# Cross-attention with positional bias and a butterfly-weight GELU feed-forward layer

A Trainium2 kernel in raw Bass, and a series of changes to it. Each change is traced through the code, then its result is given.

The kernel handles 32 batches as eight groups of four. The first block pipelines the groups through `project`, `value`, `maxima` and `attend` stages: TensorE multiplies, ScalarE takes high parts out of PSUM, VectorE takes low parts, and GpSimd splits maxima and computes `rstd` for the norms. In the last three steps TensorE, ScalarE and VectorE also build dense feed-forward weights: the down and up mixes, 24 each, form a first product in one of two `mix_tmp` slots and let VectorE add the second product to it. The second block runs the GELU feed-forward per group on those weights and stores the result. Order between engines inside a block rests on explicit semaphore counts such as `mix_first`, `mix_out`, `t_high` or `t_free`.

## The inputs

The reference program's inputs, by name, type and shape:

~~~text
x: float32 [32, 128, 256]
ctx_1024: float32 [32, 128, 256]
itok_BxS_8_8191: int32 [32, 128]
itok_BxS2_1_8191: int32 [32, 128]
mask_BxSxS2_if1: int32 [32, 128, 128]
L0_xattn_W_q: float32 [256, 256]
L0_xattn_W_k: float32 [256, 256]
L0_xattn_W_v: float32 [256, 256]
L0_xattn_W_o: float32 [256, 256]
L0_ffn_W_exp: float32 [256, 1024]
L0_ffn_b_exp: float32 [1024]
L0_ffn_up_weights: float32 [10, 512, 2, 2]
L0_ffn_up_bias: float32 [1024]
L0_ffn_down_weights: float32 [10, 512, 2, 2]
L0_ffn_W_con: float32 [1024, 256]
L0_ffn_b_con: float32 [256]
L0_ffn_down_bias: float32 [256]
~~~

## The kernel

This version passes the check below. Parts that the changes do not touch are left out, as marked.

~~~python
from collections import namedtuple
from functools import partial
from contextlib import ExitStack
import concourse.bass as bass
from concourse import mybir
ALU = mybir.AluOpType
ACT = mybir.ActivationFunctionType
AX_X = mybir.AxisListType.X
F32 = mybir.dt.float32
F32R = mybir.dt.float32r
BF16 = mybir.dt.bfloat16
I32 = mybir.dt.int32
P = 128
BATCHES = 32
DM = 256
KD = DM // P
HEADS, HD = 16, 16
HID = 1024
HC = HID // P
GB = 4
G = BATCHES // GB
GT = GB * P
BLOCK_STAGES = 7
MIX_STAGES = 3
PARTS = 3
HH = 8
VW = 32
EPS = 1e-5
MASKED = -(2.0 ** 100)
SCORE_ROWS = 6 * HD + 2 * PARTS
SCORE_ROWS_M = SCORE_ROWS + PARTS
HID_BUFS = 4
LAG = 2
MIX_TMP = 2
STACK_DMAS = 8
FACTOR_AT = [HC * (2 ** (k + 1) - 2) for k in range(BLOCK_STAGES)]
FACTOR_N = HC * (2 ** (BLOCK_STAGES + 1) - 2)
MIX_UP = [(k, blk * 2 * s + sub, blk * 2 * s + sub + s, blk * s + sub)
          for k, s in enumerate((1, 2, 4)) for blk in range(HC // (2 * s)) for sub in range(s)]
MIX_DOWN = [x for k in (2, 1, 0) for x in MIX_UP if x[0] == k]
def build(nc, x, ctx_t, masks, pos, slopes, w_attn, w_exp_t, w_con, up_bias, out_bias,
          up_factors, down_factors, up_mix, down_mix, ones, out):
    part_scr = nc.dram_tensor("part_scr", (2, 2, PARTS, DM, GT), BF16).ap()
    pos_scr = nc.dram_tensor("pos_scr", (2, PARTS, P, GT), BF16).ap()
    max_scr = nc.dram_tensor("max_scr", (GB, PARTS * HEADS, P), BF16).ap()
    with ExitStack() as stack:
        def sb(name, shape, dt=F32):
            return stack.enter_context(nc.sbuf_tensor(name, shape, dt))
        def sem(name):
            return stack.enter_context(nc.semaphore(name))
        def region(name, *lives):
            tensors, size = [], 0
            for n, life in enumerate(lives):
                words = 0
                with ExitStack() as at_start:
                    for m, (shape, dt) in enumerate(life):
                        tensors.append(at_start.enter_context(nc.sbuf_tensor(f"{name}_{n}_{m}", [P, *shape], dt)))
# ... lines 58 to 119 left out
        psum = stack.enter_context(nc.psum_tensor("psum", [P, 8, 512], F32))
# ... lines 121 to 127 left out
        factors_in = sem("factors_in")
        waits_passed = sem("waits_passed")
        x_in = [sem(f"x_in{r}") for r in range(2)]
        ctx_in = sem("ctx_in")
        mask_in = sem("mask_in")
        ident_ready = sem("ident_ready")
        ones_ready = sem("ones_ready")
        ones_in = [sem(f"ones_in{r}") for r in range(2)]
        w_high = sem("w_high")
        w_split = sem("w_split")
        pos_val, pos_hi, pos_rest, pos_mid, pos_split = (sem(f"pos_{n}") for n in ("val", "hi", "rest", "mid", "split"))
        pos_stored = sem("pos_stored")
        grow = sem("grow")
        pre_full = sem("pre_full")
        pre_free = sem("pre_free")
        mix_first = sem("mix_first")
        mix_out = sem("mix_out")
        made_full = sem("made_full")
        made_high = sem("made_high")
        made_free = sem("made_free")
        bias_ready = sem("bias_ready")
        stats_done, var_done, eps_done, rstd_done, xn_done = (
            sem(f"{n}_done") for n in ("stats", "var", "eps", "rstd", "xn"))
        bank_full = [[sem(f"bank_full{s}{c}") for c in range(2)] for s in range(2)]
        bank_free = [[sem(f"bank_free{s}{c}") for c in range(2)] for s in range(2)]
        pair_full = [sem(f"pair_full{c}") for c in range(2)]
        pair_free = [sem(f"pair_free{c}") for c in range(2)]
        turn_full = sem("turn_full")
        turn_free = sem("turn_free")
        pv_full = sem("pv_full")
        pv_free = sem("pv_free")
# ... lines 159 to 183 left out
        FIRST_STEP, LOOP_STEP, LOOP_TURNS, LAST_STEP = -2, 1, 2, G
        BUTTERFLIES = {G - 2: "down mixes", G - 1: "up mixes", G: "products"}
        def stages(step):
            return [g if 0 <= g < G else None for g in (step, step - 1, step + 2, step + 1)]
        SCORE_T = [("exp", 1, 2 * GB), ("max", 0, 0), ("turn_x", 2, 1), ("query", 2, 1)]
        SCORE = [("max", 0, 2 * GB), ("value", 3, 1), ("output", 1, 1)]
        PAIR = [("key", 3, 1), ("attn", 1, 1)]
# ... lines 191 to 218 left out
        def wait(eng, s, value):
            if not (isinstance(value, int) and value <= 0):
                eng.wait_ge(s, value)
        def wait_apart(eng, s, value):
            if isinstance(value, int):
                wait(eng, s, value)
            else:
                eng.wait_ge(s, value)
                eng.sem_inc(waits_passed, 1)
        def groups(first, turn=0):
            return [None if g is None else Group(g + 2 * turn, g, turn) for g in stages(first)]
        def opening(step):
            for j in range(FIRST_STEP, 0):
                step(None, *groups(j))
        def pipeline(eng, step, begin=0):
            for j in range(begin, LOOP_STEP):
                step(None, *groups(j))
            with eng.Fori(0, LOOP_TURNS) as turn:
                step(None, *groups(LOOP_STEP, turn))
                step(None, *groups(LOOP_STEP + 1, turn))
            for j in range(LOOP_STEP + 2 * LOOP_TURNS, LAST_STEP + 1):
                step(BUTTERFLIES.get(j), *groups(j))
# ... lines 241 to 251 left out
        def norm_apply(dve, g, n, batches=range(GB)):
            xg = x_all[:, bass.ds(GB * g, GB), :]
            if batches[0] == 0:
                dve.wait_ge(rstd_done, n + 1)
            for b in batches:
                last = nc.vector.tensor_scalar(xn[:, b, :], xg[:, b, :], mean_var[:, b, 0:1], rstd[:, b:b + 1],
                                               ALU.subtract, ALU.mult)
                if b == GB - 1:
                    last.then_inc(xn_done, 1)
        def norm_rstd(pool, n):
            wait_apart(pool, var_done, n + 1)
            nc.gpsimd.tensor_scalar(var_eps[:, :], mean_var[:, :, 1], EPS, None, ALU.add).then_inc(eps_done, 1)
            wait_apart(pool, eps_done, n + 1)
            nc.gpsimd.tensor_tensor(rstd[:, :], var_eps[:, :], neg_half[:, :], ALU.pow).then_inc(rstd_done, 1)
        T = [psum[:, c, :] for c in range(2)]
        def turn_ffn_tokens(pe, g):
            pe.wait_ge(xn_done, g + 1 + G)
            for c in range(2):
                wait(pe, t_free[c], g)
                for b in range(GB):
                    last = nc.tensor.transpose(T[c][:, b * P:(b + 1) * P], xn[:, b, c * P:(c + 1) * P], ident[:, :])
                last.then_inc(t_full[c], 1)
        def take_ffn_tokens(act, g):
            for c in range(2):
                act.wait_ge(t_full[c], g + 1)
                nc.scalar.activation(xh[:, c, :], T[c], ACT.Copy).then_inc(t_high, 1)
        def split_ffn_tokens(dve, g):
            for c in range(2):
                dve.wait_ge(t_high, 2 * g + c + 1)
                nc.vector.tensor_tensor(xl[:, c, :], T[c], xh[:, c, :].bitcast(F32), ALU.subtract)\
                    .then_inc(t_free[c], 1)
        def mixes():
            for d, (bufs, plan) in ((1, ([mix_spare[:, :, 0:DM], down_a], MIX_DOWN)), (0, ([mix_spare, wet], MIX_UP))):
                for n, (k, a, b, pair) in enumerate(plan):
                    src, dst = bufs[n // 4 % 2], bufs[1 - n // 4 % 2]
                    w = mixw[d][:, k, pair, :]
                    wa0, wb0, wa1, wb1 = (0, 1, 2, 3) if d == 0 else (0, 2, 1, 3)
                    yield src, dst, a, b, a, w[:, wa0:wa0 + 1], w[:, wb0:wb0 + 1]
                    yield src, dst, a, b, b, w[:, wa1:wa1 + 1], w[:, wb1:wb1 + 1]
        PRODUCT_TURNS = (0, 1, 3, 4, 6)
        all_mixes = list(enumerate(mixes()))
        N_MIX = len(all_mixes) // 2
        STAGE_MIX = N_MIX // MIX_STAGES
        DOWN_MIX_TURNS = (0, 0, 0, 0, 4, 9, 14, 19, 24)
        def mix_turn(butterfly, i):
            if butterfly == "down mixes":
                return all_mixes[DOWN_MIX_TURNS[i]:DOWN_MIX_TURNS[i + 1]]
            if butterfly == "up mixes":
                return all_mixes[N_MIX + 3 * i:N_MIX + 3 * (i + 1)]
            return []
        def mix_source_ready(eng, n):
            if n == 0:
                eng.wait_ge(small_in, 48)
                eng.wait_ge(wc_in, 16)
                eng.wait_ge(parts_done, 4 * G)
            elif n == N_MIX:
                eng.wait_ge(pre_free, HC // 2)
            elif n % STAGE_MIX == 0:
                eng.wait_ge(mix_out, n)
        last_block = (BLOCK_STAGES - 1) % 2
        SLOT = [psum[:, 0:2, :], psum[:, 2:4, :]]
        PV, TURN = psum[:, 4, :], psum[:, 5, :]
        PAIR_BANK = [psum[:, 6, :], psum[:, 7, :]]
        HALF_TOKENS = [slice(0, GT // 2), slice(GT // 2, GT)]
        flat = "p a b -> p (a b)"
        made_pieces = [(w1h[:, k, :], w1l[:, k, :]) for k in range(KD)]
        made_pieces += [(blocks[1 - last_block].rearrange(flat), None)]
        made_pieces += [tuple(w[:, c:c + HC // 2, :].rearrange(flat) for w in (w2h, w2l)) for c in (0, HC // 2)]
        def use(s, name, g):
            return at(slot_table[s], name, g)
        def max_use(g, i):
            return (i % 2, use(i % 2, "max", g) + i // 2) if g.start == 0 else (1, use(1, "max", g) + i)
        def bank_is_full(eng, s, name, g, c):
            eng.wait_ge(bank_full[s][c], use(s, name, g) + 1)
        def round_of(g):
            return g.start // 2 + g.turn
        with nc.Block() as block:
            @block.sync
            def _(sp):
                def load_x(g, n_round):
                    sp.dma_start(x_all[:, bass.ds(GB * g, GB), :],
                                 x[bass.ds(GB * g, GB)].rearrange("b p n -> p b n")).then_inc(x_in[n_round], 16)
                def load_ctx(g):
                    sp.dma_start(ctx_raw[:], ctx_t[bass.ds(g, 1)].rearrange("g p k n -> p (g k) n"))\
                        .then_inc(ctx_in, 16)
# ... lines 337 to 342 left out
                def store_max(g, b):
                    wait_apart(sp, turn_free, turn_at("rows", g, b) + 1)
                    sp.dma_start(max_scr[b], max_rows[:, b, :]).then_inc(max_stored[b], 16)
                def load_max(g, b):
                    wait_apart(sp, max_stored[b], 16 * (g.n + 1))
                    sp.dma_start(q_stack[g.start % 2][SCORE_ROWS:SCORE_ROWS_M, :, b * P:(b + 1) * P],
                                 max_scr[b].rearrange("(a h) n -> a h n", a=PARTS)).then_inc(max_in[b], 16)
                def load_stacks(g, attend, half):
# ... lines 351 to 362 left out
                    for side, st, pieces in ((0, q_stack[r], [(0, 0, 3), (3, 0, 2), (5, 0, 1)]),
                                             (1, k_stack[r], [(0, 0, 3), (3, 1, 2), (5, 2, 1)])):
                        scr = part_scr[r, side].rearrange("a (i h) n -> (a i) h n", h=HEADS)
                        for row, part, n in pieces:
                            if side == 0 or n == 1:
                                src = scr[HD * part:HD * (part + n), :, tok]
                            else:
                                src = scr[None, HD * part:HD * (part + 1), :, tok].to_broadcast([n, HD, HEADS, GT // 2])
                            sp.dma_start(st[HD * row:HD * (row + n), :, tok], src).then_inc(stack_in[r][half], 16)
                        row = 6 * HD + (PARTS if side == 0 else 0)
                        sp.dma_start(st[row:row + PARTS, :, tok], pos_scr[side][:, bass.ds(HEADS * g.n, HEADS), tok])\
                            .then_inc(stack_in[r][half], 16)
                def step(butterfly, maxima, attend, project, value):
                    if attend:
                        store_max(attend, GB - 1)
                    def with_max(store=None, load=None):
                        if maxima and store is not None:
                            store_max(maxima, store)
                        if maxima and load is not None:
                            load_max(maxima, load)
                    if project and project.start + 1 < G:
                        load_x(project.n + 1, (project.start + 1) % 2)
                    if attend:
                        load_max(attend, GB - 1)
                    if value and value.start == G - 1:
                        sp.wait_ge(bank_full[0][1], use(0, "query", value) + 1)
                        sp.dma_start(mix_spare[:, :, 0:DM], w_con).then_inc(wc_in, 16)
                    if value:
                        store_parts(value, (2, 3))
                    if butterfly == "down mixes":
                        sp.wait_ge(parts_stored[1], 32 * G)
                        sp.dma_start(factors[:], up_factors).then_inc(factors_in, 16)
                        sp.dma_start(wet[:], w_exp_t).then_inc(wet_in, 16)
                    with_max(store=0)
                    if value:
                        load_stacks(value, attend, 0)
                    with_max(load=0)
                    with_max(store=1)
                    if value:
                        load_stacks(value, attend, 1)
                    with_max(load=1)
                    with_max(store=2)
                    g = project
                    if g:
                        wait_apart(sp, mask_ready, g.n)
                        sp.dma_start(mask_raw[:].rearrange("p s b n -> p (s b) n"),
                                     masks[bass.ds(g.n, 1)].rearrange("g p s b n -> p (g s b) n"))\
                            .then_inc(mask_in, 16)
                    with_max(load=2)
                    if g and g.start + 1 < G:
                        for half in range(2):
                            wait_apart(sp, ctx_split[half], g.n + 1)
                        load_ctx(g.n + 1)
                    if project and project.start == 0:
                        sp.wait_ge(pos_split, 1)
                        for side in range(2):
                            sp.dma_start(pos_scr[side].rearrange("a p n -> p a n"), posp[:, side]).then_inc(pos_stored, 16)
                    if g:
                        r = g.start % 2
                        for half in range(2):
                            wait_apart(sp, stack_in[r][half], 16 * STACK_DMAS * round_of(g))
                        store_parts(g, (0, 1))
                    if butterfly == "down mixes":
                        sp.wait_ge(grow, BLOCK_STAGES - 1)
                        sp.dma_start(factors[:], down_factors).then_inc(factors_in, 16)
                def load_ones(r):
                    for t, a, b in ((q_stack[r], 6 * HD, 6 * HD + PARTS), (k_stack[r], 6 * HD + PARTS, SCORE_ROWS_M)):
                        sp.dma_start(t[a:b].rearrange("p h n -> p (h n)"), ones[0:b - a, :]).then_inc(ones_in[r], 16)
# ... lines 431 to 436 left out
                for t, src in ((slope, slopes), (outb, out_bias)):
                    sp.dma_start(t[:], src).then_inc(pos_in, 16)
                sp.dma_start(all_masks.rearrange("p (g b n) -> p g (b n)", g=G, n=P),
                             masks[:, :, 0].rearrange("g p b n -> p g (b n)")).then_inc(all_masks_in, 16)
                for t, src in ((mixw[0], up_mix), (mixw[1], down_mix), (upb, up_bias)):
                    sp.dma_start(t[:], src).then_inc(small_in, 16)
                load_ones(0)
                opening(step)
# ... lines 445 to 452 left out
            def _(pool):
                nc.gpsimd.memset(neg_half[:, :], -0.5).then_inc(ident_ready, 1)
                nc.gpsimd.memset(ident[:, :], 0.0).then_inc(ident_ready, 1)
                pool.wait_ge(ident_ready, 2)
                nc.gpsimd.affine_select(out=ident[:, :], in_=ident[:, :], compare_op=ALU.not_equal, fill=1.0,
                                        base=0, pattern=[[-1, P]], channel_multiplier=1).then_inc(ident_ready, 1)
                pool.wait_ge(ident_ready, 3)
                nc.gpsimd.tensor_copy(ident_bf[:, :], ident[:, :]).then_inc(ident_ready, 1)
                def third_parts(g, pieces):
                    for n in pieces:
                        wait_apart(pool, part2_done, 4 * g.n + n + 1)
                        nc.gpsimd.tensor_tensor(parts[:, n, 2], rest[:, n % 2], parts[:, n, 1], ALU.subtract)\
                            .then_inc(parts_done, 1)
                def split_max(g, b):
                    n = 4 * g.n + b + 1
                    nm, t = neg_max[:, b, :], m_tmp[:, b]
                    wait_apart(pool, bank_free[1][1], max_use(g, 2 * b + 1)[1] + 1)
                    nc.gpsimd.tensor_scalar(t[:, 0], nm, 2.0 ** 40, None, ALU.mult).then_inc(m_over, 1)
                    wait_apart(pool, m_over, n)
                    nc.gpsimd.tensor_scalar(t[:, 1], t[:, 0], 0.0, None, ALU.mult).then_inc(m_zero, 1)
                    wait_apart(pool, m_zero, n)
                    nc.gpsimd.tensor_tensor(t[:, 2], nm, t[:, 1], ALU.add).then_inc(m_safe, 1)
                    wait_apart(pool, m_safe, n)
                    nc.gpsimd.tensor_copy(m_parts[:, b, 0], t[:, 2]).then_inc(m_hi, 1)
                    wait_apart(pool, m_hi, n)
                    nc.gpsimd.tensor_tensor(t[:, 3], t[:, 2], m_parts[:, b, 0], ALU.subtract).then_inc(m_rest, 1)
                    wait_apart(pool, m_rest, n)
                    nc.gpsimd.tensor_copy(m_parts[:, b, 1], t[:, 3]).then_inc(m_mid, 1)
                    wait_apart(pool, m_mid, n)
                    nc.gpsimd.tensor_tensor(m_parts[:, b, 2], t[:, 3], m_parts[:, b, 1], ALU.subtract)\
                        .then_inc(m_split, 1)
                def step(butterfly, maxima, attend, project, value):
                    if project and not maxima:
                        norm_rstd(pool, project.n)
                    for b in range(GB):
                        if maxima:
                            split_max(maxima, b)
                        if value and b == 0:
                            third_parts(value, (2,))
                        if project and maxima and b == 0:
                            norm_rstd(pool, project.n)
                        if value and b == 0:
                            third_parts(value, (3,))
                    if butterfly == "products":
                        norm_rstd(pool, G)
                    if project and project.start == 0:
                        for r in range(2):
                            nc.gpsimd.memset(values[r][:], 1.0).then_inc(ones_ready, 1)
                    if project:
                        wait_apart(pool, ctx_high, 2 * project.n + 1)
                        nc.gpsimd.tensor_tensor(cl[:, 0], ctx_raw[:, 0], ch[:, 0].bitcast(F32), ALU.subtract)\
                            .then_inc(ctx_split[0], 1)
                        third_parts(project, (0, 1))
                opening(step)
                pipeline(pool, step)
            @block.scalar
            def _(act):
                def exp(g, i):
                    for q in range(2):
# ... lines 512 to 516 left out
                def take_heads(g, b):
                    act.wait_ge(pv_full, 8 * g.n + 2 * b + 2)
                    if b >= 2:
                        act.wait_ge(turn_full, turn_at("heads", g, b - 2) + 1)
                    nc.scalar.activation(heads_t[b % 2][:], PV, ACT.Copy).then_inc(pv_free, 1)
                def take_rows(g, b):
                    act.wait_ge(turn_full, turn_at("rows", g, b) + 1)
                    nc.scalar.activation(max_rows[:, b, :], TURN.bitcast(BF16)[0:PARTS * HEADS, 0:P],
                                         ACT.Copy).then_inc(turn_free, 1)
                def take_values(g, c):
                    bank_is_full(act, 1, "value", g, c)
                    nc.scalar.activation(values[g.start % 2][:, 2 * c:2 * c + 2, :, 0:HD],
                                         SLOT[1][:, c, :].rearrange("p (b h d) -> p b h d", b=2, h=HEADS),
                                         ACT.Copy).then_inc(bank_free[1][c], 1)
                def first_part(g, n):
                    if n % 2 == 0:
# ... lines 533 to 538 left out
                    nc.scalar.activation(parts[:, n, 0], src, ACT.Copy,
                                         scale=HD ** -0.5 if n < 2 else 1.0).then_inc(part1_done, 1)
                def second_part(g, n):
                    if n < 2:
# ... lines 543 to 545 left out
                    act.wait_ge(s, count + 1)
                    nc.scalar.activation(parts[:, n, 1], rest[:, n % 2], ACT.Copy).then_inc(part2_done, 1)
                def take_blocks(n):
                    if n == 0:
                        act.wait_ge(mix_out, N_MIX)
                    act.wait_ge(pre_full, n + 1)
                    nc.scalar.activation(mix_spare[:, 2 * n:2 * n + 2, :], SLOT[0][:, :, 0:DM + 1], ACT.Copy)\
                        .then_inc(pre_free, 1)
                def take_product(n):
                    act.wait_ge(made_full, n + 1)
                    nc.scalar.activation(made_pieces[n][0], SLOT[1].rearrange("p a n -> p (a n)"), ACT.Copy)\
                        .then_inc(made_high, 1)
                for w in range(4):
                    act.wait_ge(wa_in[w], 16)
                    nc.scalar.activation(w_high_part[w][:], wa[:, w], ACT.Copy).then_inc(w_high, 1)
                def step(butterfly, maxima, attend, project, value):
                    if project and project.start == 1:
                        act.wait_ge(all_masks_in, 16)
                        nc.scalar.activation(mask_squares, all_masks, ACT.Square).then_inc(squares_done, 1)
                    for i in range(2 * GB):
                        if attend:
                            exp(attend, i)
                        if attend and i == 0:
                            take_rows(attend, GB - 1)
                        if attend and i >= 2 and i % 2 == 0:
                            take_heads(attend, i // 2 - 1)
                        if value and i < 2:
                            first_part(value, 2 + i)
                        if value and 2 <= i < 4:
                            second_part(value, i)
                        if maxima and i in (4, 6):
                            take_rows(maxima, i // 2 - 2)
                        for n, (src, dst, a, b, o, wfirst, wsecond) in mix_turn(butterfly, i):
                            mix_source_ready(act, n)
                            if n >= MIX_TMP:
                                act.wait_ge(mix_out, n - MIX_TMP + 1)
                            nc.scalar.activation(mix_tmp[:, n % MIX_TMP, 0:src.shape[2]], src[:, a, :], ACT.Copy,
                                                 scale=wfirst).then_inc(mix_first, 1)
                        if butterfly == "products" and i in PRODUCT_TURNS:
                            take_product(PRODUCT_TURNS.index(i))
                    if attend:
                        take_heads(attend, GB - 1)
                    if project:
                        for c in range(2):
                            bank_is_full(act, 0, "turn_x", project, c)
                            nc.scalar.activation(xh[:, c, :], SLOT[0][:, c, :], ACT.Copy).then_inc(x_high, 1)
                    if maxima:
                        take_rows(maxima, 2)
                    if value:
                        if value.start < 2:
                            act.wait_ge(ones_ready, 2)
                        take_values(value, 0)
                    if butterfly == "down mixes":
# ... lines 599 to 603 left out
                    if attend:
                        for c in range(2):
                            act.wait_ge(pair_full[c], at(pair_table, "attn", attend) + 1)
                            nc.scalar.activation(ah[:, c, :], PAIR_BANK[c], ACT.Copy).then_inc(a_high, 1)
                    if butterfly == "products":
                        take_ffn_tokens(act, 0)
                    if project:
                        act.wait_ge(ctx_in, 16 * (project.n + 1))
                        for c in range(2):
                            nc.scalar.activation(ch[:, c], ctx_raw[:, c], ACT.Copy).then_inc(ctx_high, 1)
                    if butterfly == "down mixes":
                        take_blocks(2)
# ... lines 616 to 624 left out
            def _(dve):
# ... lines 626 to 634 left out
                def normalise(g, b):
# ... lines 636 to 642 left out
                    nc.vector.tensor_tensor(attn[:, b].rearrange("p (h d) -> p h d", d=HD), turned[:, :, 0:HD],
                                            recip[:, b % 2][:, :, None].to_broadcast([P, HEADS, HD]),
                                            ALU.mult).then_inc(turn_free, 1)
                def make_rest(g, n):
                    dve.wait_ge(part1_done, 4 * g.n + n + 1)
# ... lines 648 to 674 left out
                def split_weight(w):
                    dve.wait_ge(w_high, w + 1)
                    nc.vector.tensor_tensor(w_low_part[w][:], wa[:, w], w_high_part[w][:].bitcast(F32), ALU.subtract)\
                        .then_inc(w_split, 1)
                def split_positions():
                    dve.wait_ge(pos_in, 48)
                    for side in range(2):
                        nc.vector.tensor_scalar(posf[:, side], posi[:, side], slope[:, side:side + 1], None,
                                                ALU.mult).then_inc(pos_val, 1)
                    dve.wait_ge(pos_val, 2)
                    nc.vector.tensor_copy(posp[:, :, 0], posf[:]).then_inc(pos_hi, 1)
                    dve.wait_ge(pos_hi, 1)
                    nc.vector.tensor_tensor(posr[:], posf[:], posp[:, :, 0], ALU.subtract).then_inc(pos_rest, 1)
                    dve.wait_ge(pos_rest, 1)
                    nc.vector.tensor_copy(posp[:, :, 1], posr[:]).then_inc(pos_mid, 1)
                    dve.wait_ge(pos_mid, 1)
                    nc.vector.tensor_tensor(bias_sum[:], outb[:, 0], outb[:, 1], ALU.add).then_inc(bias_ready, 1)
                    nc.vector.tensor_tensor(posp[:, :, 2], posr[:], posp[:, :, 1], ALU.subtract).then_inc(pos_split, 1)
                def step(butterfly, maxima, attend, project, value):
                    if project:
                        dve.wait_ge(x_in[project.start % 2], 16 * (round_of(project) + 1))
                    for i in range(2 * GB):
# ... lines 697 to 701 left out
                            make_rest(value, i + 1)
                        if attend and i >= 3 and i % 2:
                            normalise(attend, (i - 3) // 2)
                        if project and maxima and i < 2:
                            norm_stats(project.n, range(2 * i, 2 * i + 2))
                        if project and i == (2 if maxima else 0):
                            if not maxima:
                                norm_stats(project.n, range(GB))
                            norm_measure(dve, project.n)
                            if project.start == 0:
                                split_weight(0)
                        if project and maxima and i in (4, 5):
                            norm_apply(dve, project.n, project.n, range(2 * i - 8, 2 * i - 6))
                        for n, (src, dst, a, b, o, wfirst, wsecond) in mix_turn(butterfly, i):
                            mix_source_ready(dve, n)
                            dve.wait_ge(mix_first, n + 1)
                            nc.vector.scalar_tensor_tensor(dst[:, o, :], src[:, b, :], wsecond,
                                                           mix_tmp[:, n % MIX_TMP, 0:src.shape[2]], ALU.mult,
                                                           ALU.add).then_inc(mix_out, 1)
                        if butterfly == "down mixes":
                            for k in {6: (1, 2, 3), 7: (4, 5)}.get(i, ()):
                                grow_blocks(0, k)
                        if butterfly == "products" and i == 0:
                            dve.wait_ge(mix_out, 2 * N_MIX)
                            nc.vector.tensor_tensor(hid_bias[:], wet[:, :, DM], upb[:], ALU.add).then_inc(bias_ready, 1)
                        if butterfly == "products" and i - 1 in PRODUCT_TURNS and i != 4:
                            split_product_low(PRODUCT_TURNS.index(i - 1))
                        if butterfly == "products" and i == 2:
                            norm_stats(0, range(GB))
                            norm_measure(dve, G)
                        if butterfly == "products" and i == 6:
# ... lines 733 to 735 left out
                    if project:
                        if project.start == 0:
                            split_weight(1)
                        for c in range(2):
                            dve.wait_ge(x_high, 2 * project.n + c + 1)
                            nc.vector.tensor_tensor(xl[:, c, :], SLOT[0][:, c, :], xh[:, c, :].bitcast(F32),
                                                    ALU.subtract).then_inc(bank_free[0][c], 1)
                    if attend:
                        normalise(attend, GB - 1)
                    if attend:
                        for c in range(2):
                            dve.wait_ge(a_high, 2 * attend.n + c + 1)
                            nc.vector.tensor_tensor(al[:, c, :], PAIR_BANK[c], ah[:, c, :].bitcast(F32),
                                                    ALU.subtract).then_inc(pair_free[c], 1)
                    if butterfly == "products":
                        split_ffn_tokens(dve, 0)
# ... lines 752 to 763 left out
                    if value:
                        dve.wait_ge(mask_in, 16 * (value.n + 1))
                        nc.vector.tensor_scalar(mask_add[value.start % 2][:], mask_raw[:], 0.0, MASKED,
                                                ALU.is_equal, ALU.mult).then_inc(mask_ready, 1)
                    if project:
                        for n in range(2):
# ... lines 770 to 779 left out
                dve.wait_ge(least_found, 1)
                nc.vector.tensor_scalar(row_masked[:], row_least[:], 0.0, None, ALU.is_equal).then_inc(rows_found, 1)
                dve.wait_ge(masked_full, 1)
                nc.vector.tensor_scalar(masked[:], TURN[:, 0:GB], -2.0, None, ALU.mult).then_inc(masked_ready, 1)
                pipeline(dve, step)
            @block.tensor
            def _(pe):
# ... lines 787 to 838 left out
                def turn_others(maxima, attend, i):
                    if maxima and i in (4, 6, 8):
                        turn_max(maxima, i // 2 - 2)
                    if attend and i in (4, 6, 8, 10):
                        turn_attn(attend, i // 2 - 2)
                def split_product(dst, pairs, first_in_bank):
                    terms = [(l, r_) for (lh, ll), (rh, rl) in pairs for l, r_ in ((lh, rh), (ll, rh), (lh, rl))]
                    for i, (l, r_) in enumerate(terms):
# ... lines 847 to 849 left out
                def tokens_product(name, g, c, a_h, a_l, w):
# ... lines 851 to 858 left out
                    last.then_inc(bank_full[1][c], 1)
                def projection(dst, m, w, a_h, a_l):
                    cols = slice(m * P, (m + 1) * P)
                    return split_product(dst, [((w_high_part[w][:, k, cols], w_low_part[w][:, k, cols]), (a_h[:, k, :], a_l[:, k, :]))
                                               for k in range(KD)], True)
# ... lines 864 to 882 left out
                def make_product(g, n):
                    if n == 0:
                        pe.wait_ge(bank_free[1][1], use(1, "output", g))
                        pe.wait_ge(mix_out, 2 * N_MIX)
                    elif n == 3:
                        pe.wait_ge(made_high, 3)
# ... lines 889 to 905 left out
                def step(with_masks, butterfly, maxima, attend, project, value):
# ... lines 907 to 957 left out
                    if project:
# ... lines 959 to 962 left out
                        for m in range(2):
                            projection(SLOT[0][:, m, :], m, 0, xh, xl).then_inc(bank_full[0][m], 1)
                    if butterfly == "down mixes":
                        exp_blocks(attend, 2)
# ... lines 967 to 971 left out
                        for c in range(2):
                            tokens_product("output", attend, c, ah, al, 3)
                    if butterfly == "down mixes":
                        exp_blocks(attend, 3)
                opening(partial(step, True))
                pe.wait_ge(rows_found, 1)
                nc.tensor.matmul(TURN[:, 0:GB], row_masked[:, 0:1].to_broadcast([P, P]), neg_half[:, :],
                                 start=True, stop=True).then_inc(masked_full, 1)
                step(True, None, *groups(0))
                pe.wait_ge(masked_ready, 1)
                any_masked = pe.value_load(masked[0:1, 0:1], min_val=0, max_val=P)
                with pe.If(any_masked > 0):
                    pipeline(pe, partial(step, True), 1)
                with pe.Else():
                    pipeline(pe, partial(step, False), 1)
        HB = [psum[:, i, :] for i in (2, 3, 6, 7)]
        Y = [psum[:, 4 + c, :] for c in range(2)]
        with nc.Block() as block:
            @block.sync
            def _(sp):
                with sp.Fori(0, G) as g:
                    wait_apart(sp, y_done, 2 * g + 2)
                    sp.dma_start(out[bass.ds(GB * g, GB)].rearrange("b p n -> p b n"), y_out[:]).then_inc(stored, 16)
                sp.wait_ge(stored, 16 * G)
            @block.gpsimd
            def _(pool):
                def residual(g):
                    wait_apart(pool, stored, 16 * g)
                    nc.gpsimd.tensor_tensor(x_res[:], x_all[:, bass.ds(GB * g, GB), :],
                                            bias_sum[:, None, :].to_broadcast([P, GB, DM]), ALU.add)\
                        .then_inc(res_ready, 1)
                residual(0)
                with pool.Fori(1, G) as g:
                    norm_rstd(pool, g + G)
                    residual(g)
            @block.scalar
            def _(act):
                def hidden(g):
                    for c in range(HC):
                        act.wait_ge(h_full, 8 * g + c + 1)
                        buf = c % HID_BUFS
                        if c >= HID_BUFS:
                            act.wait_ge(ffn_used, 8 * g + c - HID_BUFS + 1)
                        nc.scalar.activation(gf[:, buf], HB[buf], ACT.Gelu, bias=hid_bias[:, c:c + 1])
                        nc.scalar.activation(gh[:, buf], HB[buf], ACT.Gelu, bias=hid_bias[:, c:c + 1])\
                            .then_inc(g_done, 1)
                with act.Fori(0, G - 1) as g:
                    hidden(g)
                    take_ffn_tokens(act, g + 1)
                hidden(G - 1)
            @block.vector
            def _(dve):
                def hidden(g, chunks):
                    for c in chunks:
                        dve.wait_ge(g_done, 8 * g + c + 1)
                        buf = c % HID_BUFS
                        nc.vector.tensor_tensor(gl[:, buf], gf[:, buf], gh[:, buf].bitcast(F32), ALU.subtract)\
                            .then_inc(g_split, 1)
                def finish(g):
                    dve.wait_ge(res_ready, g + 1)
                    dve.wait_ge(ffn_used, 8 * g + 8)
                    for c in range(2):
                        nc.vector.tensor_tensor(y_out[:, 2 * c:2 * c + 2].rearrange("p b n -> p (b n)"), Y[c],
                                                x_res[:, 2 * c:2 * c + 2].rearrange("p b n -> p (b n)"), ALU.add)\
                            .then_inc(y_done, 1)
                with dve.Fori(0, G - 1) as g:
                    hidden(g, range(2))
                    norm_stats(g + 1, range(GB))
                    norm_measure(dve, g + 1 + G)
                    hidden(g, range(2, 5))
                    norm_apply(dve, g + 1, g + 1 + G)
                    hidden(g, range(5, HC))
                    split_ffn_tokens(dve, g + 1)
                    finish(g)
                hidden(G - 1, range(HC))
                finish(G - 1)
            @block.tensor
            def _(pe):
                def up(g, c):
                    if c >= HID_BUFS:
                        pe.wait_ge(g_done, 8 * g + c - HID_BUFS + 1)
                    n = 0
                    cols = slice(c * P, (c + 1) * P)
                    for k in range(KD):
                        for w, t in ((w1h, xh), (w1l, xh), (w1h, xl)):
                            last = nc.tensor.matmul(HB[c % HID_BUFS], w[:, k, cols], t[:, k, :], start=(n == 0),
                                                    stop=(n == 5))
                            n += 1
                    last.then_inc(h_full, 1)
                def down(g, c):
                    pe.wait_ge(g_split, 8 * g + c + 1)
                    for b in range(GB):
                        tok = slice(b * P, (b + 1) * P)
                        for i, (t, w) in enumerate(((gh, w2h), (gl, w2h), (gh, w2l))):
                            last = nc.tensor.matmul(Y[b // 2][:, (b % 2) * DM:(b % 2 + 1) * DM], t[:, c % HID_BUFS, tok],
                                                    w[:, c, :], start=(c == 0 and i == 0 and b % 2 == 0),
                                                    stop=(c == HC - 1 and i == 2), skip_group_check=True)
                    last.then_inc(ffn_used, 1)
                def group_ffn(g, ahead):
                    for c in range(2):
                        pe.wait_ge(t_free[c], g + 1)
                    for c in range(HC):
                        up(g, c)
                        if c >= LAG and c < HC - 1:
                            down(g, c - LAG)
                    if ahead:
                        turn_ffn_tokens(pe, g + 1)
                    for c in range(HC - 1 - LAG, HC):
                        down(g, c)
                with pe.Fori(0, G - 1) as g:
                    group_ffn(g, True)
                group_ffn(G - 1, False)
def _mix_weights(w, np):
    out = np.empty((P, MIX_STAGES, HC // 2, 4), w.dtype)
    for k, _, _, pair in MIX_UP:
        out[:, k, pair] = w[BLOCK_STAGES + k, pair * P:(pair + 1) * P].reshape(P, 4)
    return out
# ... lines 1089 to 1098 left out
def kernel(x, ctx_1024, itok_BxS_8_8191, itok_BxS2_1_8191, mask_BxSxS2_if1, L0_xattn_W_q, L0_xattn_W_k,
# ... lines 1100 to 1104 left out
    def arr(a):
        return np.asarray(a)
# ... lines 1107 to 1110 left out
    def by_chunk(a):
        return a.reshape(-1, P, a.shape[-1]).transpose(1, 0, 2)
    def side_order(w):
        return w.T.reshape(DM, HEADS, HD).transpose(0, 2, 1).reshape(DM, DM)
    weights = [side_order(arr(L0_xattn_W_q)), side_order(arr(L0_xattn_W_k)), arr(L0_xattn_W_v).T, arr(L0_xattn_W_o).T]
    arrays = {
# ... lines 1117 to 1120 left out
        "slopes": np.tile(np.stack([-slope, slope], 1), (G, 1)),
# ... lines 1122 to 1134 left out
    args = [nc.dram_tensor(f"in_{n}", a.shape, mybir.dt.from_np(a.dtype), kind="ExternalInput").ap()
            for n, a in arrays.items()]
    args.append(nc.dram_tensor("out_x", (BATCHES, P, DM), F32, kind="ExternalOutput").ap())
# ... lines 1138 to 1141 left out
~~~

## The check

Each version is built for the chip and then run in the instruction-level simulator with its race detector on. The run must end, and the outputs must be finite and agree with the reference within bounds. A version can fail by a data race (a PSUM bank conflict among them), a semaphore race, a deadlock, NaN or inf, wrong values, a read of memory that it has not written, or a refusal by the build. The simulator fills memory that was never written with NaN and refuses most reads of bytes that still belong to an earlier tile.

## Change 1, to the kernel above

~~~diff
--- before.py
+++ after.py
@@ -140,7 +140,7 @@
         grow = sem("grow")
         pre_full = sem("pre_full")
         pre_free = sem("pre_free")
-        mix_first = sem("mix_first")
+        mix_first = [sem(f"mix_first{r}") for r in range(2)]
         mix_out = sem("mix_out")
         made_full = sem("made_full")
         made_high = sem("made_high")
@@ -299,6 +299,8 @@
             if butterfly == "up mixes":
                 return all_mixes[N_MIX + 3 * i:N_MIX + 3 * (i + 1)]
             return []
+        def pool_multiplies(n):
+            return n % 2 == 1 and n >= N_MIX
         def mix_source_ready(eng, n):
             if n == 0:
                 eng.wait_ge(small_in, 48)
@@ -481,10 +483,19 @@
                     wait_apart(pool, m_mid, n)
                     nc.gpsimd.tensor_tensor(m_parts[:, b, 2], t[:, 3], m_parts[:, b, 1], ALU.subtract)\
                         .then_inc(m_split, 1)
+                def first_products(butterfly, i):
+                    for n, (src, _, a, _, _, wfirst, _) in mix_turn(butterfly, i):
+                        if pool_multiplies(n):
+                            mix_source_ready(pool, n - 1)
+                            if n >= MIX_TMP:
+                                pool.wait_ge(mix_out, n - MIX_TMP + 1)
+                            nc.gpsimd.tensor_scalar(mix_tmp[:, n % MIX_TMP, 0:src.shape[2]], src[:, a, :], wfirst,
+                                                    None, ALU.mult).then_inc(mix_first[n % MIX_TMP], 1)
                 def step(butterfly, maxima, attend, project, value):
                     if project and not maxima:
                         norm_rstd(pool, project.n)
                     for b in range(GB):
+                        first_products(butterfly, 2 * b)
                         if maxima:
                             split_max(maxima, b)
                         if value and b == 0:
@@ -493,6 +504,7 @@
                             norm_rstd(pool, project.n)
                         if value and b == 0:
                             third_parts(value, (3,))
+                        first_products(butterfly, 2 * b + 1)
                     if butterfly == "products":
                         norm_rstd(pool, G)
                     if project and project.start == 0:
@@ -576,11 +588,13 @@
                         if maxima and i in (4, 6):
                             take_rows(maxima, i // 2 - 2)
                         for n, (src, dst, a, b, o, wfirst, wsecond) in mix_turn(butterfly, i):
+                            if pool_multiplies(n):
+                                continue
                             mix_source_ready(act, n)
                             if n >= MIX_TMP:
                                 act.wait_ge(mix_out, n - MIX_TMP + 1)
                             nc.scalar.activation(mix_tmp[:, n % MIX_TMP, 0:src.shape[2]], src[:, a, :], ACT.Copy,
-                                                 scale=wfirst).then_inc(mix_first, 1)
+                                                 scale=wfirst).then_inc(mix_first[n % MIX_TMP], 1)
                         if butterfly == "products" and i in PRODUCT_TURNS:
                             take_product(PRODUCT_TURNS.index(i))
                     if attend:
@@ -714,7 +728,7 @@
                             norm_apply(dve, project.n, project.n, range(2 * i - 8, 2 * i - 6))
                         for n, (src, dst, a, b, o, wfirst, wsecond) in mix_turn(butterfly, i):
                             mix_source_ready(dve, n)
-                            dve.wait_ge(mix_first, n + 1)
+                            dve.wait_ge(mix_first[n % MIX_TMP], n // MIX_TMP + 1)
                             nc.vector.scalar_tensor_tensor(dst[:, o, :], src[:, b, :], wsecond,
                                                            mix_tmp[:, n % MIX_TMP, 0:src.shape[2]], ALU.mult,
                                                            ALU.add).then_inc(mix_out, 1)
~~~

The change splits `mix_first` into one semaphore per `mix_tmp` slot and moves the odd-numbered first products of the up mixes from ScalarE to GpSimd. Two things are to be checked: whether `first_products` and `split_max` interleave on GpSimd in an order that the VectorE turns can satisfy, and whether `mix_source_ready(pool, n - 1)` with the `mix_out` wait covers every GpSimd read of `src` and write of `mix_tmp`.

`N_MIX` is 24, and the up mixes are `n` = 24 to 47, three per turn. GpSimd runs `first_products(butterfly, 2 * b)`, then `split_max(maxima, b)`, then `first_products(butterfly, 2 * b + 1)`. The wait in `split_max` names max unit `2 * b + 1`, and units are numbered like turns, eight per group. The mixes ahead of that unit belong to turns 0 to 2b, whose odd products are already issued: 25 precedes the wait for unit 1, while 27 and 29 follow it. No circle closes.

For `n` = 25 the call with 24 waits for `pre_free` at 4, so `mix_spare` is filled. For 33 and 41 it waits for `mix_out` at 32 and 40, so the previous stage is written.

Each product waits for `mix_out` at `n - 1`, when VectorE has finished `n - 2`, the slot's last reader. At 25 this covers ScalarE's write for 23, which VectorE awaited as `mix_first[1]` at 12. GpSimd raises it to 13 for 25, exactly `n // MIX_TMP + 1`. The weights are loaded too, because `mix_out` at 24 follows VectorE's `small_in` wait at `n` = 0. Slot and source are ordered.

Verdict: it passes the check.

Result: the version passed the check.

## Change 2, on top of change 1

~~~diff
--- before.py
+++ after.py
@@ -300,7 +300,7 @@
                 return all_mixes[N_MIX + 3 * i:N_MIX + 3 * (i + 1)]
             return []
         def pool_multiplies(n):
-            return n % 2 == 1 and n >= N_MIX
+            return n % 2 == 1 and n < N_MIX
         def mix_source_ready(eng, n):
             if n == 0:
                 eng.wait_ge(small_in, 48)
@@ -588,8 +588,6 @@
                         if maxima and i in (4, 6):
                             take_rows(maxima, i // 2 - 2)
                         for n, (src, dst, a, b, o, wfirst, wsecond) in mix_turn(butterfly, i):
-                            if pool_multiplies(n):
-                                continue
                             mix_source_ready(act, n)
                             if n >= MIX_TMP:
                                 act.wait_ge(mix_out, n - MIX_TMP + 1)
~~~

The change makes `pool_multiplies` select the odd-numbered products of the down mixes instead of the up mixes, and removes the skip from ScalarE's loop over `mix_turn`. Two things are to be checked: whether `mix_first[1]` rises once per odd `n`, as VectorE's wait for `n // MIX_TMP + 1` assumes, and whether all writes of the odd `mix_tmp` slot are ordered against one another.

Odd `n` below 24 now have two producers. `first_products` on GpSimd takes them through `pool_multiplies`, and ScalarE's loop takes every `n`. Both end in `.then_inc(mix_first[n % MIX_TMP], 1)`, so `mix_first[1]` rises twice per odd `n`, to 24 by `n` = 23. VectorE expects 12 there. Its wait for `n` = 3 is for 2, which ScalarE's and GpSimd's products of `n` = 1 supply without product 3.

For `n` = 1 GpSimd calls `mix_source_ready(pool, 0)`, which waits for `small_in`, `wc_in` and `parts_done` at 32. As 1 is below `MIX_TMP`, it does not wait for `mix_out`. ScalarE meanwhile writes slot 1 for `n` = 1, VectorE passes with `mix_first[1]` at 1 and brings `mix_out` to 2, and ScalarE then writes slot 1 for `n` = 3.

GpSimd reaches its product only after `split_max(maxima, 1)`. None of its waits for `n` = 1 counts these ScalarE writes. Its write of the odd slot is unordered against ScalarE's product 3: a data race.

Verdict: it fails with a data race.

Result: the version failed with a data race.

~~~text
RaceCondition: Single-core race (core 0)
WRITE(mix_tmp) without proper synchronization with prior op WRITE(mix_tmp) which is Activation instruction #262, but this WRITE is only synchronized with Activation instructions through #258.
Prior Instruction I-1736 : ACT Activation wait:S[mix_out]>=2 out=[dt.float32@mix_tmp_set+257:[[514, 128], [1, 256]]] in=[dt.float32@project_mem_1_0_set+257:[[2056, 128], [1, 256]], 0, dt.float32@mixw1_set+37:[[48, 128], [1, 1]], 0] func=ActivationFunctionType.Copy  update:S[mix_first1]++1
[cut]
~~~

## Change 3, on top of change 1

~~~diff
--- before.py
+++ after.py
@@ -300,7 +300,7 @@
                 return all_mixes[N_MIX + 3 * i:N_MIX + 3 * (i + 1)]
             return []
         def pool_multiplies(n):
-            return n % 2 == 1 and n >= N_MIX
+            return n % 2 == 1 and n < N_MIX
         def mix_source_ready(eng, n):
             if n == 0:
                 eng.wait_ge(small_in, 48)
~~~

The change makes `pool_multiplies` select the odd-numbered first products of the down mixes instead of the up mixes, so GpSimd computes those and ScalarE the rest. Two things are to be checked: whether GpSimd's `parts_done` wait for `n` = 1 comes after the `third_parts` it depends on, and whether `first_products` and `split_max` are ordered so that GpSimd and VectorE never wait on each other under `DOWN_MIX_TURNS`.

`third_parts` raises `parts_done` once per piece, four per group, so it reaches 32 with piece 3 of the last `value` group, at b = 0 of the "down mixes" step. `DOWN_MIX_TURNS` leaves turns 0 to 2 empty, and GpSimd meets `n` = 1 in `first_products(butterfly, 3)` at b = 1. Its wait for 32 therefore follows its own increments. The `second_part(value, i)` that piece 3 needs stands before ScalarE's mixes in turn 3.

The odd products by turn are 1, 3; 5, 7; 9, 11, 13; 15, 17; 19, 21, 23. `split_max(maxima, 1)` waits for max unit 3, with only empty turns ahead. Turn 4's products precede `split_max(maxima, 2)` and unit 5; turn 6's precede `split_max(maxima, 3)` and unit 7. Every GpSimd product that VectorE needs before the awaited unit is already issued.

`n` = 1 is the first write of its slot; from 3 on `mix_out` at `n - 1` frees the slot, and 9 and 17 wait for 8 and 16. ScalarE's write for 25 waits for 24, after VectorE consumed GpSimd's twelfth product. The hand-over is ordered.

Verdict: it passes the check.

Result: the version passed the check.
